# A change to a kernel

A Trainium2 kernel in Tile for eight cores. Each change is traced through the code before it is run; then its result is given, and at the end why.

## The inputs

From the reference program:

~~~python
kernel_name = 'mk_flamingo_gated_d2_seqx_r8_3d45a7'
~~~

The reference program's inputs, by name, type and shape, before any split over the cores:

~~~text
x: bfloat16 [8, 128, 512]
ctx_4096: bfloat16 [8, 128, 512]
mask_1x1xSxS2_ff0: bfloat16 [1, 1, 128, 128]
g_xattn: bfloat16 [2]
g_ffn: bfloat16 [2]
L0_ffn_W_base: bfloat16 [512, 512]
L0_ffn_b_base: bfloat16 [512]
L0_ffn_W_gate: bfloat16 [8, 512]
L0_ffn_A: bfloat16 [8, 16, 512]
L0_ffn_B: bfloat16 [8, 512, 16]
L1_xattn_Wq: bfloat16 [4096, 512]
L1_xattn_Wk: bfloat16 [1024, 512]
L1_xattn_Wv: bfloat16 [1024, 512]
L1_xattn_Wo: bfloat16 [512, 4096]
L1_xattn_q_norm_w: bfloat16 [128]
L1_xattn_k_norm_w: bfloat16 [128]
L1_ffn_lora_A: bfloat16 [8, 16, 512]
L1_ffn_lora_B: bfloat16 [8, 512, 16]
L1_ffn_W: bfloat16 [512, 512]
L1_ffn_bias: bfloat16 [512]
L1_ffn_lora_weights: bfloat16 [8]
~~~

## The kernel

This version passes the check below. Lines that stand in the diff are not repeated here, as marked.

~~~python
import numpy as np
import ml_dtypes
from concourse import mybir
BF = mybir.dt.bfloat16
F32 = mybir.dt.float32
ALU = mybir.AluOpType
ACT = mybir.ActivationFunctionType
AX = mybir.AxisListType
EPS = 1e-5
C8 = ("core_a", "core_b", "hbm")
RG = [list(range(8))]
def input_shard_spec():
    return {
        "x": (C8, None, None),
        "ctx_4096": (C8, None, None),
        "L0_ffn_W_base": (C8, None),
        "L0_ffn_W_gate": (C8, None),
        "L0_ffn_A": (C8, None, None),
        "L0_ffn_B": (None, C8, None),
        "L1_xattn_Wq": (C8, None),
        "L1_xattn_Wk": (C8, None),
        "L1_xattn_Wv": (C8, None),
        "L1_xattn_Wo": (None, C8),
        "L1_ffn_lora_B": (None, C8, None),
        "L1_ffn_W": (C8, None),
    }
def dft_tables():
    L, M = 128, 256
    t, s = np.arange(L), np.arange(M)
    T = {k: np.zeros((L, L)) for k in ("F1", "Fs", "C1", "C2", "VE1", "VE2", "VO1", "VO2", "WO", "IE1", "IE2", "IO1", "IO2")}
    ext = np.zeros((M, L))
    ext[s, np.minimum(s, L - 1)] = 1
    re = lambda f: np.cos(2 * np.pi * f * t / L)
    im = lambda f: -np.sin(2 * np.pi * f * t / L)
    rem = lambda f: np.cos(2 * np.pi * f * s / M) @ ext
    imm = lambda f: -np.sin(2 * np.pi * f * s / M) @ ext
    for k in range(64):
        fe, fo = 2 * k, 2 * k + 1
        z = 0.0 if k == 0 else 1.0
        w = 1.0 if k == 0 else 2.0
        T["F1"][:, k] = re(k)
        T["F1"][:, 64 + k] = re(64) if k == 0 else im(k)
        T["Fs"][:, k] = z * im(k)
        T["Fs"][:, 64 + k] = z * re(k)
        c, sn = np.cos(2 * np.pi * k * t / L), np.sin(2 * np.pi * k * t / L)
        T["C1"][k] = w / L * c
        T["C1"][64 + k] = np.cos(np.pi * t) / L if k == 0 else w / L * c
        T["C2"][k] = z * w / L * sn
        T["C2"][64 + k] = -z * w / L * sn
        T["VE1"][:, k] = rem(fe)
        T["VE1"][:, 64 + k] = rem(128) if k == 0 else imm(fe)
        T["VE2"][:, k] = z * imm(fe)
        T["VE2"][:, 64 + k] = z * rem(fe)
        T["VO1"][:, k] = rem(fo)
        T["VO1"][:, 64 + k] = imm(fo)
        T["VO2"][:, k] = imm(fo)
        T["VO2"][:, 64 + k] = rem(fo)
        T["WO"][:, k] = np.cos(2 * np.pi * fo * t / M)
        T["WO"][:, 64 + k] = -np.sin(2 * np.pi * fo * t / M)
        c, sn = np.cos(2 * np.pi * fe * t / M), np.sin(2 * np.pi * fe * t / M)
        T["IE1"][k] = w / M * c
        T["IE1"][64 + k] = np.cos(np.pi * t) / M if k == 0 else w / M * c
        T["IE2"][k] = -z * w / M * sn
        T["IE2"][64 + k] = z * w / M * sn
        c, sn = np.cos(2 * np.pi * fo * t / M), np.sin(2 * np.pi * fo * t / M)
        T["IO1"][k] = T["IO1"][64 + k] = 2 / M * c
# ... lines 67 to 72 stand in the diff
    T = dft_tables()
    table = np.concatenate([T[k] for k in ORDER], axis=1).astype(ml_dtypes.bfloat16)
    cdram = nc.inline_tensor(np.ascontiguousarray(table), name="cst_tables")
    out = outs[0]
    import contextlib
    es = contextlib.ExitStack()
    with es:
        sb = es.enter_context(tc.sbuf_pool(name="sb", bufs=1))
        wk = es.enter_context(tc.sbuf_pool(name="wk", bufs=2))
        ps = es.enter_context(tc.psum_pool(name="ps", bufs=1))
        def mm_tile(shape, dtype=F32, tag="bg", bufs=2):
            return ps.tile(shape, dtype, tag=tag, bufs=bufs, name=tag)
        ctxT_all = sb.tile([128, 8, 512], BF, name="ctxT_all")
        f0_all = sb.tile([128, 8, 388], BF, name="f0_all")
        f1_all = sb.tile([128, 8, 256], BF, name="f1_all")
        wq_all = [sb.tile([128, 8, 512], BF, name=f"wq_all{i}") for i in range(4)]
        wo_all = [sb.tile([128, 8, 512], BF, name=f"wo_all{i}") for i in range(4)]
        kT_all = sb.tile([128, 8, 128], BF, name="kT_all")
        v_all = sb.tile([128, 8, 128], BF, name="v_all")
        out_all = sb.tile([128, 8, 512], BF, name="out_all")
        shared = [ctxT_all, f0_all, f1_all, *wq_all, *wo_all, kT_all, v_all, out_all]
        cc = es.enter_context(tc.collective(replica_groups=RG, shared_outs=[s[:] for s in shared], sems=len(shared)))
        sems = {id(s): m for s, m in zip(shared, cc.sems)}
        def gather(dst, src):
            inc = cc.remote_dma_broadcast_einops(dst[:], src, remote_sem=sems[id(dst)], repeat="R p f -> S p R f")
            cc.wait_inc(sems[id(dst)], inc, acquire=[dst[:]])
        def a2a(dst, src):
            inc = cc.remote_dma_broadcast_einops(dst[:], src, remote_sem=sems[id(dst)], rearrange="R p S f -> S p R f")
            cc.wait_inc(sems[id(dst)], inc, acquire=[dst[:]])
        es.enter_context(tc.manual_schedule(engines={mybir.EngineType.PE, mybir.EngineType.DVE, mybir.EngineType.Activation, mybir.EngineType.Pool}))
        nc.scalar.preload_act_table_set("natural_log_exp_and_others")
        late = []
        I = {k: v[:] for k, v in ins.items()}
        def bcast(name):
            v = I[name].unsqueeze(0)
            return v.broadcast_to([128, v.shape[1]])
        def load(shape, name, src, eng, is_late=False):
            t = sb.tile(shape, BF, name=name)
            d = eng.dma_start(out=t[:], in_=src)
            if is_late:
                late.append((is_late, d))
            return t
        x = load([128, 512], "x", I["x"][0], nc.sync)
        ctx = load([128, 512], "ctx", I["ctx_4096"][0], nc.scalar)
        cst = sb.tile([128, len(ORDER), 128], BF, name="cst")
        cflat = cst[:].rearrange("p a b -> p (a b)")
        nc.sync.dma_start(out=cflat[:, 0:512], in_=cdram[:, 0:512])
        K = {k: cst[:, i, :] for i, k in enumerate(ORDER)}
        idt = sb.tile([128, 128], BF, name="idt")
        nc.gpsimd.memset(idt[:], 1.0)
        nc.gpsimd.affine_select(idt[:], idt[:], [[-1, 128]], ALU.is_equal, 0.0, base=0, channel_multiplier=1)
        ident = idt[:]
        epst = sb.tile([128, 1], F32, name="epst")
        nc.vector.memset(epst[:], EPS)
        onest = sb.tile([128, 128], BF, name="onest")
        nc.vector.memset(onest[:], 1.0)
        K["ones"] = onest[:]
        g4 = sb.tile([128, 4], BF, name="g4")
        nc.gpsimd.dma_start(out=g4[:, 0:2], in_=bcast("g_xattn"))
        nc.gpsimd.dma_start(out=g4[:, 2:4], in_=bcast("g_ffn"))
        f0r = sb.tile([81, 512], BF, name="f0r")
        nc.sync.dma_start(out=f0r[0:64, :], in_=I["L0_ffn_W_base"])
        nc.sync.dma_start(out=f0r[64:80, :], in_=I["L0_ffn_A"][0])
        nc.scalar.dma_start(out=f0r[80:81, :], in_=I["L0_ffn_W_gate"])
        b0 = load([64, 8, 16], "b0", I["L0_ffn_B"].rearrange("e o r -> o e r"), nc.scalar)
        nc.sync.dma_start(out=cflat[:, 512:], in_=cdram[:, 512:])
        wkr = load([128, 512], "wkr", I["L1_xattn_Wk"], nc.sync)
        wvr = load([128, 512], "wvr", I["L1_xattn_Wv"], nc.sync)
        qkn = sb.tile([128, 2], BF, name="qkn")
        nc.gpsimd.dma_start(out=qkn[:, 0:1], in_=I["L1_xattn_q_norm_w"].unsqueeze(1))
        nc.gpsimd.dma_start(out=qkn[:, 1:2], in_=I["L1_xattn_k_norm_w"].unsqueeze(1))
        wq = load([128, 4, 512], "wq", I["L1_xattn_Wq"].rearrange("(h p) d -> p h d", p=128), nc.sync, True)
        wo = load([128, 4, 512], "wo", I["L1_xattn_Wo"].rearrange("(c p) f -> p c f", p=128), nc.sync, 2)
        bias0 = load([128, 512], "bias0", bcast("L0_ffn_b_base"), nc.sync, 2)
        mask = load([128, 128], "mask", I["mask_1x1xSxS2_ff0"][0, 0], nc.sync, 2)
        a1 = load([128, 512], "a1", I["L1_ffn_lora_A"].rearrange("n r d -> (n r) d"), nc.sync, 2)
        w1r = load([64, 512], "w1r", I["L1_ffn_W"], nc.sync, 2)
        b1 = load([64, 8, 16], "b1", I["L1_ffn_lora_B"].rearrange("e o r -> o e r"), nc.sync, 2)
        cf = load([128, 1], "cf", I["L1_ffn_lora_weights"].unsqueeze(1).broadcast_to([8, 16]), nc.sync, 2)
        bias1 = load([128, 512], "bias1", bcast("L1_ffn_bias"), nc.sync, 2)
        def rsqrt_of(o, i, scale=1.0, bias=None):
            nc.scalar.activation(o, i, ACT.Ln, scale=scale, bias=epst[:, 0:1] if bias is None else bias)
            nc.scalar.activation(o, o, ACT.Exp, scale=-0.5)
        def stats(src):
            st = wk.tile([128, 6], F32, name="st")
            nc.vector.bn_stats(st[:], src)
            mv = wk.tile([128, 2], F32, name="mv")
            nc.vector.bn_aggr(mv[:], st[:])
            return mv
        def transposes(srcs, np_=128):
            tp = mm_tile([128, 4, 128], BF, tag="tr", bufs=1)
            for j, s_ in enumerate(srcs):
                nc.tensor.transpose(tp[:, j, 0:np_], s_, ident[0:np_, 0:np_])
            return tp
        def chunks(t, n=4):
            return [t[:, j * 128:(j + 1) * 128] for j in range(n)]
        B = {}
        def ctx_dft(n, f, tag, bufs):
            p_ = mm_tile([128, 512], tag=tag, bufs=bufs)
            nc.tensor.matmul(p_[:], K[f], ctx[:], start=True, stop=True)
            B[n] = sb.tile([128, 512], BF, name="s" + n)
            nc.scalar.copy(B[n][:], p_[:])
        def hold(level, after):
# ... lines 176 to 181 stand in the diff
        tp = transposes(chunks(ctx))
        mb = sb.tile([128, 1], BF, name="mb")
        nc.vector.tensor_copy(mb[:], mv[:, 0:1])
# ... lines 185 to 205 stand in the diff
            nc.scalar.activation(scr[:], src, ACT.Copy, accum_out=sm[:])
            nc.scalar.mul(sm[:], sm[:], -1.0 / 512)
            nc.scalar.activation(dst, src, ACT.Identity, bias=sm[:, 0:1])
# ... lines 209 to 226 stand in the diff
        nm = sb.tile([128, 4], F32, name="nm")
        for j in range(4):
# ... lines 229 to 276 stand in the diff
        nc.vector.reciprocal(tg[:], tg[:])
        nc.vector.tensor_scalar(tg[:], tg[:], -2.0, 1.0, ALU.mult, ALU.add)
        qk = sb.tile([128, 1], F32, name="qk")
        nc.vector.tensor_scalar(qk[:], qkn[:, 0:1], qkn[:, 1:2], 128.0 ** -0.5, ALU.mult, ALU.mult)
        at = mm_tile([128, 512], tag="acc", bufs=1)
        wpe = mm_tile([128, 512], tag="cr", bufs=3)
        nc.tensor.matmul(wpe[:], K["F1"], WT[:], start=True, stop=True)
        wpp = mm_tile([128, 512], tag="cr", bufs=3)
# ... lines 285 to 297 stand in the diff
        def ksq(hb):
            ksqs[hb] = wk.tile([128, 512], BF, name="ksq")
            nc.scalar.activation(ksqs[hb][:], kps[hb][:].rearrange("p a b -> p (a b)"), ACT.Square)
        def kssq(hb):
            sp = mm_tile([128, 512], tag="sm", bufs=1)
            nc.tensor.matmul(sp[:], K["ones"], ksqs[hb][:], start=True, stop=True)
            rks[hb] = wk.tile([128, 512], F32, name="rk")
            rsqrt_of(rks[hb][:], sp[:], scale=1.0 / 128)
        def kfin(hb):
            nc.vector.scalar_tensor_tensor(kT_m[:, 4 * hb:4 * hb + 4, :].rearrange("p a b -> p (a b)"), kps[hb][:].rearrange("p a b -> p (a b)"), qk[:, 0:1], rks[hb][:], ALU.mult, ALU.mult)
        vps = {}
        def pe_v0(hb, bs):
            if bs[0] == 0:
                vps[hb] = mm_tile([128, 4, 128])
            for b in bs:
                for j in range(4):
                    nc.tensor.matmul(vps[hb][:, b, :], ctxT_all[:, 4 * hb + b, j * 128:(j + 1) * 128], wvT[:, j, :], start=j == 0, stop=j == 3)
# ... lines 315 to 362 stand in the diff
        nc.vector.reciprocal(gs[:], gs[:])
        hw = sb.tile([128, 8, 16], BF, name="hw")
# ... lines 365 to 374 stand in the diff
        sx2 = sb.tile([128, 1], F32, name="sx2")
        nc.vector.scalar_tensor_tensor(x2[:], bp[:], sc0[:, 0:1], xpb[:], ALU.mult, ALU.add, accum_out=sx2[:])
        nc.vector.tensor_scalar(sx2[:], sx2[:], -1.0 / 512, None, ALU.mult)
# ... lines 378 to 386 stand in the diff
        x2T = sb.tile([128, 4, 128], BF, name="x2T")
        nc.vector.tensor_copy(x2T[:], tp[:])
        scr2 = wk.tile([128, 512], BF, name="scrx")
# ... lines 390 to 396 stand in the diff
        NG = len(G)
        st = [dict() for _ in G]
        def pe_q(g):
            i, h0, n = G[g]
            qp = st[g]["qp"] = mm_tile([128, n, 128])
# ... lines 402 to 415 stand in the diff
            for r in range(n):
                nc.tensor.matmul(sq[:, r:r + 1], st[g]["qs"][:, r, :], K["ones"][:, 0:1], start=True, stop=True)
            sp = st[g]["sp"] = mm_tile([128, n, 128], tag="cr", bufs=3)
            for r in range(n):
# ... lines 420 to 446 stand in the diff
            n = G[g][2]
            pt = st[g]["pt"] = mm_tile([128, n, 128], BF, tag="tr", bufs=1)
            for r in range(n):
# ... lines 450 to 466 stand in the diff
                nc.tensor.matmul(acc[:], st[g]["oT"][:, r, :], wo_all[i][:, h0 + r, :], start=g == 0 and r == 0, stop=g == NG - 1 and r == n - 1)
        f1st = {}
        def f1_c(which):
            n_, s_ = {"w1c": (64, w1r), "a1c": (128, a1)}[which]
            d_ = f1st[which] = sb.tile([n_, 512], BF, name=which)
            sm = wk.tile([n_, 1], F32, name="sm" + which)
# ... lines 473 to 552 stand in the diff
        om = sb.tile([128, 512], BF, name="om")
        nc.vector.scalar_tensor_tensor(om[:], op[:], rs3[:, 0:1], x3b[:], ALU.mult, ALU.add)
        gather(out_all, om[:])
        nc.sync.dma_start(out=out[:].rearrange("b t d -> t b d"), in_=out_all[:])
~~~

## The check

Each version is built for the chip and then run in the instruction-level simulator with its race detector on. The run must end, and the outputs must be finite and agree with the reference within bounds. A version can fail by a data race, a semaphore race, a deadlock, NaN or inf, wrong values, a read of memory that it has not written, or a refusal by the build. The simulator fills memory that was never written with NaN and refuses most reads of bytes that still belong to an earlier tile. Tile gives a tile its slot at its first write; tiles of one tag take their slots in the order in which the code first writes them, while other ready work may be reordered; a deadlock over slots is found when the kernel is built.

## Change 1, to the kernel above

~~~diff
--- before.py
+++ after.py
@@ -67,6 +67,64 @@
         T["IO2"][k] = -2 / M * sn
         T["IO2"][64 + k] = 2 / M * sn
     return T
+LAT = {("PE", "DVE"): 0.22, ("PE", "ACT"): 0.22, ("DVE", "PE"): 0.1, ("ACT", "PE"): 0.12, ("DVE", "ACT"): 0.15, ("ACT", "DVE"): 0.15, ("DVE", "POOL"): 0.25, ("POOL", "PE"): 0.15, ("ACT", "POOL"): 0.25}
+SLOTS = {"bg": 2, "cr": 3, "tr": 1, "sm": 1}
+def plan(groups, extra, ready, prefer=()):
+    ops = {}
+    def op(name, opts, deps=(), alloc=(), free=(), at=0.0):
+        ops[name] = dict(opts=opts, deps=list(deps), alloc=alloc, free=free, at=at)
+    for g, (i, h0, n) in enumerate(groups):
+        op(("q", g), [("PE", 0.24 * n)], alloc=("bg",), at=ready.get(("wq", i), 0.0))
+        op(("qT", g), [("ACT", 0.1 + 0.095 * n)], [("q", g)], free=("bg",))
+        op(("sq", g), [("DVE", 0.07 + 0.066 * n)], [("qT", g)])
+        op(("s", g), [("PE", 0.09 * n)], [("sq", g), ("qT", g)], alloc=("sm", "cr"), at=ready.get("k", 0.0))
+        op(("rq", g), [("ACT", 0.4)], [("s", g)], free=("sm",))
+        op(("stt", g), [("DVE", 0.22 + 0.4 * n)], [("s", g), ("rq", g)], free=("cr",))
+        op(("exp", g), [("ACT", 0.39 * n)], [("stt", g)])
+        fast = [("DVE", 0.12 + 0.165 * n)]
+        op(("pn", g), fast if g in prefer else [("POOL", 0.3 + 0.574 * n)], [("exp", g)])
+        op(("t", g), [("PE", 0.065 * n)], [("pn", g)], alloc=("tr",))
+        op(("pT", g), [("DVE", 0.07 + 0.066 * n)], [("t", g)], free=("tr",))
+        op(("v", g), [("PE", 0.065 * n)], [("pT", g)], alloc=("cr",), at=ready.get("v", 0.0))
+        op(("oT", g), [("ACT", 0.1 + 0.095 * n), ("DVE", 0.08 + 0.13 * n)], [("v", g)], free=("cr",))
+        op(("o", g), [("PE", 0.26 * n)], [("oT", g)], at=ready.get(("wo", i), 0.0))
+    for e in extra:
+        op(*e)
+    for g, (i, h0, n) in enumerate(groups):
+        for kind, nm in (("q", f"wq{i}"), ("o", f"wo{i}")):
+            if ("pe", nm) in ops:
+                ops[(kind, g)]["deps"].append(("pe", nm))
+    order, done, clock = [], {}, {}
+    slots = {k: [0.0] * n for k, n in SLOTS.items()}
+    held = {k: [] for k in SLOTS}
+    stage = {k: n for n, k in enumerate(("o", "oT", "v", "pT", "t", "pn", "exp", "stt", "rq", "s", "sq", "qT", "q"))}
+    todo = dict(ops)
+    while todo:
+        best = None
+        for name, o in todo.items():
+            if any(d not in done for d in o["deps"]):
+                continue
+            if any(len(held[a]) >= SLOTS[a] for a in o["alloc"]):
+                continue
+            if name[0] == "o" and name[1] > 0 and ("o", name[1] - 1) in todo:
+                continue
+            for e, dur in o["opts"]:
+                s = max([clock.get(e, 0.0), o["at"]] + [done[d][0] + (LAT.get((done[d][1], e), 0.1)) for d in o["deps"]] + [slots[a][0] + 0.1 for a in o["alloc"]])
+                key = (round(s, 2), name[1] if name[0] in stage else 50, stage.get(name[0], 50), s + dur)
+                if best is None or key < best[0]:
+                    best = (key, name, e, s, dur)
+        _, name, e, s, dur = best
+        o = todo.pop(name)
+        clock[e] = s + dur
+        done[name] = (s + dur, e)
+        for a in o["alloc"]:
+            slots[a].pop(0)
+            held[a].append(name)
+        for a in o["free"]:
+            held[a].pop(0)
+            slots[a].append(s + dur)
+        order.append((name, e, s, s + dur))
+    return order
 ORDER = ["F1", "Fs", "C1", "C2", "VE1", "VE2", "VO1", "VO2", "WO", "IE1", "IE2", "IO1", "IO2"]
 def kernel(tc, ins, outs):
     nc = tc.nc
@@ -176,6 +234,11 @@
             for l_, d_ in late:
                 if int(l_) == level:
                     tc.add_manual_dep(d_.ins, after.ins.name, mybir.DependencyInfo(mybir.DependencyClass.Sync, mybir.DependencyReason.DATA), reason="late load")
+        def spin(n, tag):
+            t_ = mm_tile([128, 512], tag=tag, bufs={"sm": 1, "cr": 3, "bg": 2}[tag])
+            for _ in range(n):
+                nc.tensor.matmul(t_[:, 0:128], onest[:], onest[:], start=True, stop=True)
+        spin(22, "sm")
         mv = stats(x[:])
         rs = wk.tile([128, 1], F32, name="rs")
         rsqrt_of(rs[:], mv[:, 1:2])
@@ -185,21 +248,21 @@
         Fr = sb.tile([128, 128], BF, name="Fr")
         nc.vector.tensor_scalar(Fr[:], K["F1"], rs[:, 0:1], None, ALU.mult)
         ctx_dft("B1", "F1", "cr", 3)
+        ctx_dft("B2", "Fs", "cr", 3)
         a0p = mm_tile([128, 512], tag="sm", bufs=1)
         nc.tensor.matmul(a0p[:, 0:1], Fr[:], mb[:], start=True, stop=True)
         A = mm_tile([128, 512], tag="cr", bufs=3)
         nc.tensor.matmul(A[:], Fr[:], x[:], start=True, stop=True)
         a0 = wk.tile([128, 1], F32, name="a0")
         nc.vector.tensor_copy(a0[:], a0p[:, 0:1])
-        ctx_dft("B2", "Fs", "cr", 3)
+        X1 = sb.tile([128, 512], BF, name="X1")
+        X2 = sb.tile([128, 512], BF, name="X2")
+        nc.vector.scalar_tensor_tensor(X1[:], A[:], a0[:, 0:1], B["B1"][:], ALU.subtract, ALU.mult)
+        nc.vector.scalar_tensor_tensor(X2[:], A[:], a0[:, 0:1], B["B2"][:], ALU.subtract, ALU.mult)
         ctxT_m = sb.tile([128, 512], BF, name="ctxT_m")
         ctc = nc.vector.tensor_copy(ctxT_m[:], tp[:].rearrange("p a b -> p (a b)"))
         hold(1, ctc)
         gather(ctxT_all, ctxT_m[:])
-        X1 = sb.tile([128, 512], BF, name="X1")
-        X2 = sb.tile([128, 512], BF, name="X2")
-        nc.vector.scalar_tensor_tensor(X1[:], A[:], a0[:, 0:1], B["B1"][:], ALU.subtract, ALU.mult)
-        nc.vector.scalar_tensor_tensor(X2[:], A[:], a0[:, 0:1], B["B2"][:], ALU.subtract, ALU.mult)
         def centre_act(dst, src, n, name):
             scr = sb.tile([n, 512], BF, name="scr" + name)
             sm = sb.tile([n, 1], F32, name="sm" + name)
@@ -209,18 +272,25 @@
         f0c = sb.tile([81, 512], BF, name="f0c")
         centre_act(f0c[:], f0r[:], 81, "f0")
         f0_m = sb.tile([128, 388], BF, name="f0_m")
-        tpb = mm_tile([128, 4, 128], BF, tag="sm", bufs=1)
+        tpb = mm_tile([128, 4, 128], BF, tag="acc", bufs=1)
         nc.tensor.transpose(tpb[:, 0, 0:64], b0[:].rearrange("o e r -> o (e r)"), ident[0:64, 0:64])
         cp = mm_tile([128, 4, 128], tag="cr", bufs=3)
         for j in range(4):
             nc.tensor.matmul(cp[:, j, :], X1[:, j * 128:(j + 1) * 128], K["C1"], start=j == 0, stop=False)
+        for j in range(4):
+            nc.tensor.matmul(cp[:, j, :], X2[:, j * 128:(j + 1) * 128], K["C2"], start=False, stop=j == 3)
         tp = transposes(chunks(f0c), 81)
-        for j in range(4):
-            nc.tensor.matmul(cp[:, j, :], X2[:, j * 128:(j + 1) * 128], K["C2"], start=False, stop=j == 3)
         nc.scalar.copy(f0_m[:, 324:388], tpb[:, 0, 0:64])
         f0e = nc.scalar.copy(f0_m[:, 0:324].rearrange("p (a b) -> p a b", a=4), tp[:, :, 0:81])
         hold(2, f0e)
         gather(f0_all, f0_m[:])
+        wkT = sb.tile([128, 4, 128], BF, name="wkT")
+        wvT = sb.tile([128, 4, 128], BF, name="wvT")
+        for d_, s_ in ((wkT, wkr), (wvT, wvr)):
+            tp = mm_tile([128, 4, 128], BF)
+            for j in range(4):
+                nc.tensor.transpose(tp[:, j, :], s_[:, j * 128:(j + 1) * 128], ident)
+            nc.scalar.copy(d_[:], tp[:])
         m9 = sb.tile([128, 4, 9], F32, name="m9")
         rep = sb.tile([128, 4, 128], F32, name="rep")
         ex = sb.tile([128, 4, 128], BF, name="ex")
@@ -229,48 +299,50 @@
             nc.vector.max(m9[:, j, 0:8], cp[:, j, :])
         nc.vector.tensor_scalar(nm[:], m9[:, :, 0], -1.0, None, ALU.mult)
         for j in range(4):
+            nc.scalar.activation(ex[:, j, :], cp[:, j, :], ACT.Exp, bias=nm[:, j:j + 1])
+        for j in range(4):
             nc.vector.match_replace(rep[:, j, :], m9[:, j, 0:8], cp[:, j, :], -3.0e38)
         nc.vector.tensor_reduce(m9[:, :, 8], rep[:], AX.X, ALU.max)
-        for j in range(4):
-            nc.scalar.activation(ex[:, j, :], cp[:, j, :], ACT.Exp, bias=nm[:, j:j + 1])
-        ctx_dft("VE1", "VE1", "bg", 2)
-        ctx_dft("VE2", "VE2", "bg", 2)
+        ctx_dft("VE1", "VE1", "cr", 3)
+        ctx_dft("VE2", "VE2", "cr", 3)
         dg = sb.tile([128, 4, 128], BF, name="dg")
         Wm = sb.tile([128, 4, 128], BF, name="Wm")
         s9 = sb.tile([128, 4], F32, name="s9")
         for j in range(4):
             nc.vector.scalar_tensor_tensor(Wm[:, j, :], cp[:, j, :], m9[:, j, 8:9], ex[:, j, :], ALU.is_ge, ALU.mult, accum_out=s9[:, j:j + 1])
         nc.vector.reciprocal(s9[:], s9[:])
-        for j in range(4):
-            nc.vector.tensor_scalar(dg[:, j, :], ident, s9[:, j:j + 1], None, ALU.mult)
-        wkT = sb.tile([128, 4, 128], BF, name="wkT")
-        wvT = sb.tile([128, 4, 128], BF, name="wvT")
-        tp = transposes(chunks(wkr))
-        nc.scalar.copy(wkT[:], tp[:])
-        ctx_dft("VO1", "VO1", "bg", 2)
-        ctx_dft("VO2", "VO2", "bg", 2)
+        ctx_dft("VO1", "VO1", "acc", 1)
+        for j in range(4):
+            if j < 2:
+                nc.vector.tensor_scalar(dg[:, j, :], ident, s9[:, j:j + 1], None, ALU.mult)
+            else:
+                nc.scalar.mul(dg[:, j, :], ident, s9[:, j:j + 1])
         kps = [mm_tile([128, 4, 128]) for _ in range(2)]
         def pe_k(hb, js):
             for j in js:
                 nc.tensor.matmul(kps[hb][:], wkT[:, j, :], ctxT_all[:, 4 * hb:4 * hb + 4, j * 128:(j + 1) * 128], start=j == 0, stop=j == 3)
-        def piece(dst, blocks, eng):
-            tp = transposes(blocks)
-            t_ = wk.tile([128, 512], BF, name="wT", bufs=8)
-            (nc.scalar.copy if eng == "act" else nc.vector.tensor_copy)(t_[:], tp[:].rearrange("p a b -> p (a b)"))
+        wTs = {}
+        def piece_t(dst, blocks):
+            wTs[id(dst)] = transposes(blocks)
+        def piece_e(dst, eng):
+            t_ = wk.tile([128, 512], BF, name="wT", bufs=5)
+            (nc.scalar.copy if eng == "ACT" else nc.vector.tensor_copy)(t_[:], wTs[id(dst)][:].rearrange("p a b -> p (a b)"))
             gather(dst, t_[:])
-        def wq_piece(i, eng):
-            piece(wq_all[i], [wq[:, i, j * 128:(j + 1) * 128] for j in range(4)], eng)
-        def wo_piece(h, eng):
-            piece(wo_all[h], [wo[:, c, h * 128:(h + 1) * 128] for c in range(4)], eng)
-        tp = transposes(chunks(wvr))
-        nc.scalar.copy(wvT[:], tp[:])
-        pe_k(0, (0,))
+        def wq_t(i):
+            piece_t(wq_all[i], [wq[:, i, j * 128:(j + 1) * 128] for j in range(4)])
+        def wo_t(h):
+            piece_t(wo_all[h], [wo[:, c, h * 128:(h + 1) * 128] for c in range(4)])
+        pe_k(0, (0, 1, 2, 3))
+        pe_k(1, (0,))
         wt = mm_tile([128, 4, 128], tag="cr", bufs=3)
         for j in range(4):
             nc.tensor.matmul(wt[:, j, :], Wm[:, j, :], dg[:, j, :], start=True, stop=True)
-        pe_k(0, (1,))
         WT = sb.tile([128, 512], BF, name="WT")
         nc.scalar.copy(WT[:], wt[:].rearrange("p a b -> p (a b)"))
+        wq_t(0)
+        piece_e(wq_all[0], "DVE")
+        pe_k(1, (1,))
+        ctx_dft("VO2", "VO2", "sm", 1)
         tg = sb.tile([128, 4], F32, name="tg")
         nc.scalar.activation(tg[:], g4[:], ACT.Exp, scale=2.0)
         nc.vector.tensor_scalar(tg[:], tg[:], 1.0, None, ALU.add)
@@ -285,13 +357,15 @@
         nc.tensor.matmul(wpp[:], K["WO"], WT[:], start=True, stop=True)
         wpo = sb.tile([128, 512], BF, name="wpo")
         nc.scalar.copy(wpo[:], wpp[:])
-        pe_k(0, (2, 3))
+        wpeb = sb.tile([128, 512], BF, name="wpeb")
         ys = []
-        for par, w_ in (("E", wpe), ("O", wpo)):
-            for q in ("1", "2"):
-                y = wk.tile([128, 512], BF, name="y", bufs=4)
-                nc.vector.tensor_tensor(y[:], w_[:], B["V" + par + q][:], ALU.mult)
-                ys.append((K["I" + par + q], y))
+        for w_, q in ((wpe, "E1"), (wpo, "O1"), (wpo, "O2"), (wpeb, "E2")):
+            y = wk.tile([128, 512], BF, name="y", bufs=4)
+            nc.vector.tensor_tensor(y[:], w_[:], B["V" + q][:], ALU.mult)
+            if q == "E1":
+                nc.scalar.copy(wpeb[:], wpe[:])
+            ys.append((K["I" + q], y))
+        pe_k(1, (2, 3))
         ksqs, rks = {}, {}
         kT_m = sb.tile([128, 8, 128], BF, name="kT_m")
         v_m = sb.tile([128, 8, 128], BF, name="v_m")
@@ -315,48 +389,49 @@
         def vfin(hb, eng):
             (nc.scalar.copy if eng == "act" else nc.vector.tensor_copy)(v_m[:, 4 * hb:4 * hb + 4, :], vps[hb][:])
         ksq(0)
-        wq_piece(0, "act")
-        for n in range(2):
-            nc.tensor.matmul(at[:], ys[n][0], ys[n][1][:], start=n == 0, stop=False)
+        wq_t(1)
         kssq(0)
-        for n in range(2, 4):
-            nc.tensor.matmul(at[:], ys[n][0], ys[n][1][:], start=False, stop=n == 3)
+        ksq(1)
+        for n in range(4):
+            nc.tensor.matmul(at[:], ys[n][0], ys[n][1][:], start=n == 0, stop=n == 3)
+        piece_e(wq_all[1], "ACT")
         xb = sb.tile([128, 512], BF, name="xb1")
         sx1 = sb.tile([128, 1], F32, name="sx1")
         nc.vector.scalar_tensor_tensor(xb[:], at[:], tg[:, 0:1], x[:], ALU.mult, ALU.add, accum_out=sx1[:])
-        pe_k(1, (0, 1))
         def act_rstd(name, src, s_):
-            nc.vector.tensor_scalar(s_[:], s_[:], -1.0 / 512, None, ALU.mult)
             scr = wk.tile([128, 512], BF, name="scrx")
             vs = sb.tile([128, 1], F32, name="vs" + name)
-            nc.scalar.activation(scr[:], src[:], ACT.Square, bias=s_[:, 0:1], accum_out=vs[:])
-            rsqrt_of(vs[:], vs[:], scale=1.0 / 512)
+            nc.scalar.activation(scr[:], src[:], ACT.Square, accum_out=vs[:])
+            eb = sb.tile([128, 1], F32, name="eb" + name)
+            nc.vector.scalar_tensor_tensor(eb[:], s_[:], -1.0 / 512 ** 2, s_[:], ALU.mult, ALU.mult)
+            nc.vector.tensor_scalar(eb[:], eb[:], EPS, None, ALU.add)
+            rsqrt_of(vs[:], vs[:], scale=1.0 / 512, bias=eb[:, 0:1])
             return vs
+        tp = mm_tile([128, 4, 128], BF, tag="cr", bufs=3)
+        for j in range(4):
+            nc.tensor.transpose(tp[:, j, :], xb[:, j * 128:(j + 1) * 128], ident)
         rs = act_rstd("1", xb, sx1)
-        tp = mm_tile([128, 4, 128], BF, tag="cr", bufs=3)
-        for j in range(4):
-            nc.tensor.transpose(tp[:, j, :], xb[:, j * 128:(j + 1) * 128], ident)
-        kfin(0)
         x1T = sb.tile([128, 4, 128], BF, name="x1T")
         nc.vector.tensor_copy(x1T[:], tp[:])
+        kssq(1)
+        kfin(0)
         xpb = sb.tile([128, 512], F32, name="xpb")
         nc.gpsimd.tensor_scalar(xpb[:], bias0[:], tg[:, 2:3], None, ALU.mult)
         nc.gpsimd.tensor_tensor(xpb[:], xpb[:], xb[:], ALU.add)
-        pe_k(1, (2,))
         hg = mm_tile([128, 8, 17], tag="cr", bufs=3)
         for j in range(4):
             nc.tensor.matmul(hg[:], x1T[:, j, :], f0_all[:, :, j * 81 + 64:j * 81 + 81], start=j == 0, stop=j == 3)
+        wq_t(2)
         g8 = wk.tile([128, 8], F32, name="g8")
         nc.vector.max(g8[:], hg[:, :, 16])
-        nb = wk.tile([128, 1], F32, name="nb")
-        nc.vector.tensor_scalar(nb[:], g8[:, 0:1], rs[:, 0:1], -1.0, ALU.mult, ALU.mult)
+        gl = wk.tile([128, 8], F32, name="gl")
+        nc.vector.tensor_scalar(gl[:], hg[:, :, 16], g8[:, 0:1], None, ALU.subtract)
         ge = wk.tile([128, 8], F32, name="ge")
-        nc.scalar.activation(ge[:], hg[:, :, 16], ACT.Exp, bias=nb[:, 0:1], scale=rs[:, 0:1])
+        nc.scalar.activation(ge[:], gl[:], ACT.Exp, scale=rs[:, 0:1])
         bp = mm_tile([128, 512], tag="acc", bufs=1)
         for j in range(4):
             nc.tensor.matmul(bp[:].rearrange("p (a b) -> p a b", a=8), x1T[:, j, :], f0_all[:, :, j * 81:j * 81 + 64], start=j == 0, stop=False)
-        pe_k(1, (3,))
-        ksq(1)
+        piece_e(wq_all[2], "ACT")
         gw = wk.tile([128, 8], F32, name="gw")
         gs = wk.tile([128, 1], F32, name="gs")
         nc.vector.scalar_tensor_tensor(gw[:], hg[:, :, 16], g8[:, 1:2], ge[:], ALU.is_ge, ALU.mult, accum_out=gs[:])
@@ -365,10 +440,15 @@
         nc.vector.scalar_tensor_tensor(hw[:], hg[:, :, 0:16], gs[:, 0:1], gw[:].unsqueeze(2).broadcast_to([128, 8, 16]), ALU.mult, ALU.mult)
         tp = mm_tile([128, 4, 128], BF, tag="cr", bufs=3)
         nc.tensor.transpose(tp[:, 0, :], hw[:].rearrange("p a b -> p (a b)"), ident)
-        kssq(1)
+        pe_v0(0, (0,))
+        kfin(1)
+        a2a(kT_all, kT_m[:])
         hwT = sb.tile([128, 128], BF, name="hwT")
         nc.vector.tensor_copy(hwT[:], tp[:, 0, :])
         nc.tensor.matmul(bp[:].rearrange("p (a b) -> p a b", a=8), hwT[:], f0_all[:, :, 324:388], start=False, stop=True)
+        pe_v0(0, (1, 2, 3))
+        vfin(0, "act")
+        pe_v0(1, (0, 1))
         sc0 = wk.tile([128, 1], F32, name="sc0")
         nc.vector.tensor_tensor(sc0[:], rs[:], tg[:, 2:3], ALU.mult)
         x2 = sb.tile([128, 512], F32, name="x2")
@@ -378,9 +458,6 @@
         xb2 = sb.tile([128, 512], BF, name="xb2")
         nc.vector.tensor_scalar(xb2[:, 0:256], x2[:, 0:256], sx2[:, 0:1], None, ALU.add)
         nc.scalar.activation(xb2[:, 256:512], x2[:, 256:512], ACT.Identity, bias=sx2[:, 0:1])
-        wq_piece(1, "act")
-        kfin(1)
-        a2a(kT_all, kT_m[:])
         tp = mm_tile([128, 4, 128], BF, tag="cr", bufs=3)
         for j in range(4):
             nc.tensor.transpose(tp[:, j, :], xb2[:, j * 128:(j + 1) * 128], ident)
@@ -390,7 +467,12 @@
         eps1 = sb.tile([128, 1], F32, name="eps1")
         nc.scalar.activation(scr2[:], xb2[:], ACT.Square, accum_out=eps1[:])
         nc.vector.tensor_scalar(eps1[:], eps1[:], EPS / 512, EPS * EPS, ALU.mult, ALU.add)
+        pe_v0(1, (2, 3))
+        vfin(1, "act")
+        a2a(v_all, v_m[:])
         x2b = sb.tile([128, 512], F32, name="x2b")
+        nc.gpsimd.tensor_scalar(x2b[:], bias1[:], tg[:, 3:4], None, ALU.mult)
+        nc.gpsimd.tensor_tensor(x2b[:], x2b[:], x2[:], ALU.add)
         acc = mm_tile([128, 512], tag="acc", bufs=1)
         G = [(i, 4 * hb, 4) for i in range(4) for hb in range(2)]
         G = G[:-1] + [(3, 4, 2), (3, 6, 2)]
@@ -402,14 +484,16 @@
             for r in range(n):
                 for j in range(4):
                     nc.tensor.matmul(qp[:, r, :], wq_all[i][:, h0 + r, j * 128:(j + 1) * 128], x2T[:, j, :], start=j == 0, stop=j == 3)
-        def dve_q(g):
-            n = G[g][2]
-            st[g]["qT"] = wk.tile([128, n, 128], BF, name="qT")
-            nc.vector.tensor_copy(st[g]["qT"][:], st[g]["qp"][:])
-        def act_sq(g):
-            n = G[g][2]
-            st[g]["qs"] = wk.tile([128, n, 128], BF, name="qs")
-            nc.scalar.activation(st[g]["qs"][:], st[g]["qp"][:], ACT.Square)
+        def evac(eng, d_, s_):
+            (nc.scalar.copy if eng == "ACT" else nc.vector.tensor_copy)(d_, s_)
+        def do_qT(g, eng):
+            n = G[g][2]
+            st[g]["qT"] = wk.tile([128, n, 128], BF, name="qT", bufs=3)
+            evac(eng, st[g]["qT"][:], st[g]["qp"][:])
+        def do_sq(g):
+            n = G[g][2]
+            st[g]["qs"] = wk.tile([128, n, 128], BF, name="qs", bufs=3)
+            nc.vector.tensor_tensor(st[g]["qs"][:], st[g]["qT"][:], st[g]["qT"][:], ALU.mult)
         def pe_s(g):
             i, h0, n = G[g]
             sq = st[g]["sq"] = mm_tile([128, 512], tag="sm", bufs=1)
@@ -420,27 +504,27 @@
                 nc.tensor.matmul(sp[:, r, :], st[g]["qT"][:, r, :], kT_all[:, h0 + r, :], start=True, stop=True)
         def act_rq(g):
             n = G[g][2]
-            rq = st[g]["rq"] = wk.tile([128, n], F32, name="rq")
+            rq = st[g]["rq"] = wk.tile([128, n], F32, name="rq", bufs=6)
             rsqrt_of(rq[:], st[g]["sq"][:, 0:n], scale=1.0 / 128, bias=eps1[:, 0:1])
         def dve_s(g):
             n = G[g][2]
-            s = st[g]["s"] = wk.tile([128, n, 128], F32, name="s")
+            s = st[g]["s"] = wk.tile([128, n, 128], F32, name="s", bufs=3)
             for r in range(n):
                 nc.vector.scalar_tensor_tensor(s[:, r, :], st[g]["sp"][:, r, :], st[g]["rq"][:, r:r + 1], mask[:], ALU.mult, ALU.add)
-            nx = st[g]["nx"] = wk.tile([128, n], F32, name="nx")
+            nx = st[g]["nx"] = wk.tile([128, n], F32, name="nx", bufs=6)
             nc.vector.tensor_reduce(nx[:], s[:], AX.X, ALU.max, negate=True)
         def act_exp(g):
             n = G[g][2]
-            p = st[g]["p"] = wk.tile([128, n, 128], BF, name="p")
-            den = st[g]["den"] = wk.tile([128, n], F32, name="den")
+            p = st[g]["p"] = wk.tile([128, n, 128], BF, name="p", bufs=4)
+            den = st[g]["den"] = wk.tile([128, n], F32, name="den", bufs=6)
             for r in range(n):
                 nc.scalar.activation(p[:, r, :], st[g]["s"][:, r, :], ACT.Exp, bias=st[g]["nx"][:, r:r + 1], accum_out=den[:, r:r + 1])
-        def norm(g):
-            n = G[g][2]
-            pn = st[g]["pn"] = wk.tile([128, n, 128], BF, name="pn")
-            rd = wk.tile([128, n], F32, name="rd")
+        def norm(g, eng):
+            n = G[g][2]
+            pn = st[g]["pn"] = wk.tile([128, n, 128], BF, name="pn", bufs=6)
+            rd = wk.tile([128, n], F32, name="rd", bufs=6)
             nc.vector.reciprocal(rd[:], st[g]["den"][:])
-            e_ = nc.gpsimd if g < NG - 3 else nc.vector
+            e_ = nc.gpsimd if eng == "POOL" else nc.vector
             for r in range(n):
                 e_.tensor_scalar(pn[:, r, :], st[g]["p"][:, r, :], rd[:, r:r + 1], None, ALU.mult)
         def pe_t(g):
@@ -450,17 +534,17 @@
                 nc.tensor.transpose(pt[:, r, :], st[g]["pn"][:, r, :], ident)
         def dve_t(g):
             n = G[g][2]
-            st[g]["pT"] = wk.tile([128, n, 128], BF, name="pT")
+            st[g]["pT"] = wk.tile([128, n, 128], BF, name="pT", bufs=3)
             nc.vector.tensor_copy(st[g]["pT"][:], st[g]["pt"][:])
         def pe_v(g):
             i, h0, n = G[g]
             ot = st[g]["ot"] = mm_tile([128, n, 128], tag="cr", bufs=3)
             for r in range(n):
                 nc.tensor.matmul(ot[:, r, :], v_all[:, h0 + r, :], st[g]["pT"][:, r, :], start=True, stop=True)
-        def act_v(g):
-            n = G[g][2]
-            st[g]["oT"] = wk.tile([128, n, 128], BF, name="oT")
-            nc.scalar.copy(st[g]["oT"][:], st[g]["ot"][:])
+        def do_v(g, eng):
+            n = G[g][2]
+            st[g]["oT"] = wk.tile([128, n, 128], BF, name="oT", bufs=3)
+            evac(eng, st[g]["oT"][:], st[g]["ot"][:])
         def pe_o(g):
             i, h0, n = G[g]
             for r in range(n):
@@ -473,80 +557,60 @@
             nc.vector.tensor_reduce(sm[:], s_[:], AX.X, ALU.add)
             nc.vector.tensor_scalar(sm[:], sm[:], -1.0 / 512, None, ALU.mult)
             nc.vector.tensor_scalar(d_[:], s_[:], sm[:, 0:1], None, ALU.add)
-        def f1_b():
-            tp = transposes([b1[:].rearrange("o e r -> o (e r)")], 64)
+        def f1_bt():
+            f1st["tp"] = transposes([b1[:].rearrange("o e r -> o (e r)")], 64)
+        def f1_be():
             cf2 = sb.tile([128, 1], F32, name="cf2")
             nc.vector.tensor_scalar(cf2[:], cf[:], 2.0, None, ALU.mult)
             b1T = f1st["b1T"] = sb.tile([128, 64], BF, name="b1T")
-            nc.vector.tensor_scalar(b1T[:], tp[:, 0, 0:64], cf2[:, 0:1], None, ALU.mult)
+            nc.vector.tensor_scalar(b1T[:], f1st["tp"][:, 0, 0:64], cf2[:, 0:1], None, ALU.mult)
         def f1_mm():
-            fp = mm_tile([128, 4, 64], tag="cr", bufs=3)
+            fp = f1st["fp"] = mm_tile([128, 4, 64], tag="cr", bufs=3)
             for j in range(4):
                 nc.tensor.matmul(fp[:, j, :], f1st["a1c"][:, j * 128:(j + 1) * 128], f1st["b1T"][:], start=True, stop=False)
                 nc.tensor.matmul(fp[:, j, :], f1st["w1c"][:, j * 128:(j + 1) * 128], ident[0:64, 0:64], start=False, stop=True)
+        def f1_e():
             f1_m = sb.tile([128, 256], BF, name="f1_m")
-            nc.scalar.copy(f1_m[:], fp[:].rearrange("p a b -> p (a b)"))
+            nc.scalar.copy(f1_m[:], f1st["fp"][:].rearrange("p a b -> p (a b)"))
             gather(f1_all, f1_m[:])
-        def on(f, g):
-            if 0 <= g < NG:
-                f(g)
-        def lag(it, normal, short):
-            return [g for g in range(NG) if it == g + (short if g >= NG - 3 else normal)]
-        for it in range(NG + 5):
-            on(pe_s, it - 1)
-            on(act_rq, it - 1)
-            if it == 0:
-                f1_c("w1c")
-                pe_q(0)
-                act_sq(0)
-                dve_q(0)
-                pe_v0(0, (0, 1, 2, 3))
-                vfin(0, "act")
-                pe_v0(1, (0, 1, 2, 3))
-                vfin(1, "act")
-                a2a(v_all, v_m[:])
-                wq_piece(2, "act")
-                f1_c("a1c")
-                continue
-            on(act_exp, it - 2)
-            for g in lag(it, 4, 3):
-                pe_t(g)
-                dve_t(g)
-            on(dve_s, it - 1)
-            on(pe_q, it)
-            for g in lag(it, 4, 3):
-                pe_v(g)
-            on(act_sq, it)
-            on(dve_q, it)
-            for g in lag(it, 4, 3):
-                act_v(g)
-            for g in lag(it, 5, 4):
-                pe_o(g)
-            on(norm, it - 2)
-            if it == 1:
-                wo_piece(0, "act")
-                wq_piece(3, "act")
-                nc.gpsimd.tensor_scalar(x2b[:], bias1[:], tg[:, 3:4], None, ALU.mult)
-                nc.gpsimd.tensor_tensor(x2b[:], x2b[:], x2[:], ALU.add)
-            if it == 2:
-                wo_piece(1, "dve")
-                wo_piece(2, "dve")
-            if it == 3:
-                wo_piece(3, "dve")
-                f1_b()
-                f1_mm()
+        extra = []
+        for name, at_ in (("wo0", 0.5), ("wq3", 1.0), ("wo1", 3.0), ("wo2", 5.0), ("wo3", 7.0)):
+            extra.append((("pt", name), [("PE", 0.26)], (), ("tr",), (), at_))
+            extra.append((("pe", name), [("ACT", 0.48), ("DVE", 0.34)], (("pt", name),), (), ("tr",), at_))
+        extra += [
+            (("f1", "w1c"), [("DVE", 1.3)], (), (), (), 0.0),
+            (("f1", "a1c"), [("DVE", 1.3)], (("f1", "w1c"),), (), (), 0.0),
+            (("f1", "bt"), [("PE", 0.1)], (), ("tr",), (), 8.0),
+            (("f1", "be"), [("DVE", 0.3)], (("f1", "bt"),), (), ("tr",), 8.0),
+            (("f1", "mm"), [("PE", 0.7)], (("f1", "be"), ("f1", "a1c")), ("cr",), (), 8.0),
+            (("f1", "e"), [("ACT", 0.27)], (("f1", "mm"),), (), ("cr",), 8.0),
+        ]
+        ready = {("wq", 2): 2.0, ("wq", 3): 8.0, "k": 1.0, "v": 5.0, ("wo", 0): 6.0, ("wo", 1): 12.0, ("wo", 2): 15.0, ("wo", 3): 18.0}
+        dst = {f"wo{i}": wo_all[i] for i in range(4)}
+        dst.update({f"wq{i}": wq_all[i] for i in range(4)})
+        run = {
+            "q": lambda g, e: pe_q(g), "qT": do_qT, "sq": lambda g, e: do_sq(g), "s": lambda g, e: pe_s(g),
+            "rq": lambda g, e: act_rq(g), "stt": lambda g, e: dve_s(g), "exp": lambda g, e: act_exp(g), "pn": norm,
+            "t": lambda g, e: pe_t(g), "pT": lambda g, e: dve_t(g), "v": lambda g, e: pe_v(g), "oT": do_v, "o": lambda g, e: pe_o(g),
+            "pt": lambda n, e: (wq_t if n[1] == "q" else wo_t)(int(n[2])), "pe": lambda n, e: piece_e(dst[n], e),
+            "f1": lambda n, e: {"w1c": lambda: f1_c(n), "a1c": lambda: f1_c(n), "bt": f1_bt, "be": f1_be, "mm": f1_mm, "e": f1_e}[n](),
+        }
+        for (kind, arg), eng, t0, t1 in plan(G, extra, ready, (3, 6, NG - 1)):
+            run[kind](arg, eng)
         xb3 = sb.tile([128, 512], BF, name="xb3")
         sx3 = sb.tile([128, 1], F32, name="sx3")
         nc.vector.scalar_tensor_tensor(xb3[:], acc[:], tg[:, 1:2], x2[:], ALU.mult, ALU.add, accum_out=sx3[:])
         rs3 = act_rstd("3", xb3, sx3)
         x3b = sb.tile([128, 512], F32, name="x3b")
         nc.vector.scalar_tensor_tensor(x3b[:], acc[:], tg[:, 1:2], x2b[:], ALU.mult, ALU.add)
+        spin(8, "bg")
         tp = mm_tile([128, 4, 128], BF, tag="cr", bufs=3)
         for j in range(4):
             nc.tensor.transpose(tp[:, j, :], xb3[:, j * 128:(j + 1) * 128], ident)
         x3T = sb.tile([128, 4, 128], BF, name="x3T")
         nc.vector.tensor_copy(x3T[:], tp[:])
         nc.vector.tensor_tensor(rs3[:], rs3[:], tg[:, 3:4], ALU.mult)
+        spin(5, "bg")
         op = mm_tile([128, 512], tag="cr", bufs=3)
         for j in range(4):
             nc.tensor.matmul(op[:].rearrange("p (a b) -> p a b", a=8), x3T[:, j, :], f1_all[:, :, j * 64:(j + 1) * 64], start=j == 0, stop=j == 3)
~~~

### Trace

1. Hunks in order.
 - Adds `plan`, a greedy list scheduler with PSUM counts `SLOTS` (bg 2, cr 3, tr 1, sm 1).
 - Adds `spin` (PE writes to sm, later bg).
 - Moves B2 ahead of a0p, and X1 and X2 ahead of the ctxT copy; moves `tpb` to tag acc.
 - Moves the wkT/wvT transposes to bg; VE1/VE2 go to cr, VO1 to acc, VO2 to sm.
 - Splits `dg` between DVE and ACT.
 - Splits `piece` into `piece_t`/`piece_e`, with `wT` cut from 8 to 5 bufs.
 - Adds `wpeb`, new `act_rstd` algebra and `gl`; moves the v work earlier.
 - Gives the attention tiles explicit bufs (qT 3, qs 3, s 3, p 4, pn 6, pT 3, oT 3).
 - Replaces the fixed loop by `for (kind, arg), eng, t0, t1 in plan(...)`.

2. PSUM banks: bg 2 + cr 3 + tr 1 + sm 1 + acc 1 = 8, which fits. The sm order is spin, a0p, VO2, kssq(0), kssq(1); each predecessor's reader is written before the next first write. The acc order is tpb, VO1, at, bp, acc, with the same property.

3. The cr order is B1, B2, A, cp, VE1, VE2, wt, wpe, wpp. cp takes B1's slot, VE1 takes B2's, and VE2 takes A's after X2. wt follows the VE1 copy. In bg, kps[0] and kps[1] follow the two weight transposes, vps[0] follows `kfin(0)`, and vps[1] follows `kfin(1)`, which is written before `pe_v0(1, (0, 1))`. No cycle here.

4. Accumulation: cp keeps `start=j == 0` on the first matmul only. The Trainium skill's PSUM page says a clear covers the whole bank and later unflagged matmuls overwrite where bits are clear, so C1 for j=1..3 overwrites and C2 adds. The transposes moved out of the middle use another bank.

5. `act_rstd`: `s_` is now the raw sum, `eb` = EPS − (sum/512)², and Ln sees Σx²/512 + eb, so variance plus EPS. `gl` gives exp(rs·(hg − max)), as before. E2 through bf16 `wpeb` is only a rounding. `spin` reads `onest`, written by `nc.vector.memset`, and its output is never read.

6. Does `plan` itself finish? `stt`, `rq`, `qT`, `oT`, `pT`, `pe`, `be` and `e` free slots without taking any, so PSUM progress is always possible. Emission respects PSUM counts. It does not count SBUF bufs: `alloc` never names qT, s, p, pT or oT. Can an emitted write need a slot whose last reader is emitted later, behind it on the same engine? PE, DVE, ACT and Pool are under `manual_schedule`, so code order is each queue's order. The plan has to be run.

7. NG = 9; groups 0–6 have n=4, groups 7 and 8 have n=2. Durations for n=4: q .96, qT .48, sq .334, s .36, rq .4, stt 1.82, exp 1.56, Pool pn 2.596, t .26, pT .334, v .26, o 1.04. First trips:
 - DVE: w1c 0–1.3, a1c 1.4–2.7.
 - PE: q0 .1–1.06, q1 to 2.02, q2 to 2.98, q3 to 3.94, s0 to 4.3, q4 to 5.26, s1 to 5.62, q5 to 6.58, s2 to 6.94, `pt wo0` to 7.2.
 - ACT: qT0 1.28, qT1 2.24, qT2 3.2, qT3 4.16 (after s0), qT4 5.48 (after s1), qT5 6.8 (after s2).
 The three qT slots are respected.

8. `pt wo0` holds tr until `pe wo0`, whose key carries 50 and loses ties: it lands on ACT 11.2–11.68. tr is reusable at 11.78, just before t0 (11.84), so `pt wq3` takes it. `pe wq3` runs on DVE 13.17–13.51. At 13.61 t0 beats `pt wo1` (0 against 50).

9. From here a pattern holds: when pT(g) ends, v(g) and the next tr user become ready together. v(g) wins, then t(g+1) beats `pt wo1` if its pn is ready.
 - t1 16.30; oT0 on DVE 16.72–17.32; o0 17.42–18.46.
 - v1 18.46, t2 18.72; oT1 on ACT 18.94–19.42; o1 19.54–20.58.
 - v2 20.58, t3 20.84; oT2 on DVE 21.06–21.66.
 - pT3 ends near 22.0; v3 22.1, t4 22.36; oT3 on ACT 22.58–23.06.
 - pn5 on Pool ends 24.03; pT4 24.05–24.38; v4 24.48, t5 24.74–25.0.
 So `wo1` has not yet been transposed. o2 is group (1, 0, 4) and has dep `("pe", "wo1")`, so neither o2 nor anything later in `o` is emitted.

10. The next stretch.
 - s8 23.56–23.74, and rq8 on ACT 23.96–24.36, since ACT was free from 23.46.
 - exp6 on ACT 24.36–25.92, then exp7 25.92–26.70.
 - DVE: stt7 24.38–25.40, oT4 25.40–26.00, pT5 26.00–26.34, pn6 (in `prefer`) 26.34–27.12.
 - PE: v5 26.44–26.70. t6 cannot start before 27.22, so `pt wo1` finally runs at 26.70–26.96.

11. Now oT tiles 2, 3 and 4 fill `bufs=3`, all unread because o2 is not emitted. oT5 is ready at 26.70 + .22 = 26.92. ACT is free from 26.70 and DVE only from 27.12, so oT5 goes to ACT at 26.92–27.40. `pe wo1` is ready at 26.96 + .22 = 27.18. DVE takes stt8 at 27.12 first, running to 28.14. The cheapest place left for `pe wo1` is ACT at 27.40; exp8 must wait for stt8. `pe wo1` is thus emitted on ACT after oT5.

12. The cycle:
 - oT5's first write on ACT needs oT2's slot.
 - oT2's last reader is `pe_o(2)`, which reads `wo_all[1]`.
 - `wo_all[1]` is filled by `gather(dst, t_[:])` inside `piece_e(wo_all[1], "ACT")`.
 - That copy stands behind oT5 on ACT.
 A remote core cannot break it: all cores run the same order and each must contribute its wo1 block.

13. Is the ACT choice fragile? `pe wo1` on DVE would need a start at or below 27.12, but its transpose ends at 26.96 and needs .22. The key compares start first, so stt8 (27.12) precedes 27.18. oT5 before `pe wo1` rests on 26.92 against 27.18. Both margins exceed the rounding to 0.01.

14. Remaining places: p, pn, rq, nx and den at 4 or 6 are not exceeded up to this point. `nc.scalar.mul(dg[:, j, :], ident, s9[:, j:j + 1])` passes a [128,1] pointer operand; the ScalarE page allows a per-partition scale, though whether the builder's `mul` wrapper accepts it is not shown. Lines 315–362 do not bear on the oT cycle.

15. Weighing: the early reorderings close, the algebra closes, and PSUM slots close. The one fault is the planner's blindness to the three oT buffers, which puts oT5 ahead of the wo1 evacuation on ACT. The order is computed at build time, so it occurs on every run, and a slot cycle is found when the kernel is built. The forecast is a deadlock; the residual doubt is an arithmetic slip in the hand-run plan.

Verdict before the run: it deadlocks (chance of passing: 14 in 100).

### Result

The version deadlocked.

~~~text
concourse.bass_interp.DeadlockException: Deadlock detected!
Tile oT_1010 (needed by I-1011, InstTensorCopy from kernel.py::488) is waiting for a slot of tag 'oT' (without tag= or offset=, a tile's tag is its name) of pool 'wk' (bufs=3); all of that tag's slots are held by oT_929, oT_950, oT_964.
If the tiles on a line above must be live at the same time, raise bufs= for their tag or give some of them another tag.
Core 0, ins I-1029, InstTensorTensor from kernel.py::496 deadlocked waiting for instruction I-1011, InstTensorCopy from kernel.py::488 to start in instruction I-1029
Core 0, ins I-1035, InstTensorTensor from kernel.py::496 deadlocked waiting for instruction I-1029, InstTensorTensor from kernel.py::496 to start in instruction I-1035
Core 0, ins I-1037, InstMatmult from kernel.py::501 deadlocked waiting for instruction I-1029, InstTensorTensor from kernel.py::496 to complete in instruction I-1037
Core 0, ins I-1038, InstMatmult from kernel.py::501 deadlocked waiting for instruction I-1029, InstTensorTensor from kernel.py::496 to complete in instruction I-1038
Core 0, ins I-1038, InstMatmult from kernel.py::501 deadlocked waiting for instruction I-1037, InstMatmult from kernel.py::501 to start in instruction I-1038
Core 0, ins I-1039, InstMatmult from kernel.py::501 deadlocked waiting for instruction I-1037, InstMatmult from kernel.py::501 to start in instruction I-1039
Core 0, ins I-1040, InstMatmult from kernel.py::501 deadlocked waiting for ins
~~~

## Trying a fix

Tile oT_1010, written by copy I-1011, waits for one of three oT slots held by oT_929, oT_950 and oT_964. `plan` does not count oT. Recounted, `f1 bt` takes tr at 11.78, being shorter than `pt wq3`; `pt wq3` runs at 23.53 and `pt wo1` at 26.41. The holders are oT2 to oT4; oT5 goes to DVE at 26.15. Behind it stand I-1029 and I-1035, the squares of groups 6 and 7. Scores I-1037 and I-1038 of group 6 need I-1029 and precede o2 on PE (27.19 against 27.55), but o2 frees oT2. The last line is cut. `bufs=3` in `do_v` is one short. A fourth slot keeps the planned order. SBUF looks nearly full, so the equal-sized pn tag gives up one of six.

~~~diff
--- before.py
+++ after.py
@@ -522,5 +522,5 @@
         def norm(g, eng):
             n = G[g][2]
-            pn = st[g]["pn"] = wk.tile([128, n, 128], BF, name="pn", bufs=6)
+            pn = st[g]["pn"] = wk.tile([128, n, 128], BF, name="pn", bufs=5)
             rd = wk.tile([128, n], F32, name="rd", bufs=6)
             nc.vector.reciprocal(rd[:], st[g]["den"][:])
@@ -544,5 +544,5 @@
         def do_v(g, eng):
             n = G[g][2]
-            st[g]["oT"] = wk.tile([128, n, 128], BF, name="oT", bufs=3)
+            st[g]["oT"] = wk.tile([128, n, 128], BF, name="oT", bufs=4)
             evac(eng, st[g]["oT"][:], st[g]["ot"][:])
         def pe_o(g):
~~~

With four slots oT5 needs only oT1's, freed by o1, and oT6 comes well after o2. With five pn slots, pn5 needs t0's, emitted about 8 units earlier. The qT, qs, s, p, pT and wT counts hold in the same recount. The two tags trade 1 KiB per partition, so the SBUF total is unchanged. The remaining risk is a race or value fault that the deadlock hid. Chance of passing: 84 in 100.

The patched version passed the check.

The pass confirms that a fourth `oT` slot removes the cycle, and that `pn` at five suffices. It does not show that the SBUF total needed the trade, which is a guess; not run on a chip. "Scores I-1037 and I-1038" is wrong: line 501 is the `K["ones"]` row-sum matmul of `pe_s`. The fault is cured for this order; `plan` still ignores SBUF tags such as `qT`, `s` and `p`.

## Why change 1 failed

Under `manual_schedule` code order is each listed engine's order, so a tile's write deadlocks when the readers that could free a slot for it all stand behind it, on the same engine or through the waits of other engines. Here the squares of group 6 stand behind oT5's copy on DVE, and the matmuls that read them stand ahead of o2 on PE. `plan` avoids this by emitting the write after the op that frees the slot, but for the PSUM tags only. Before the change `bufs=2` sufficed. The fixed loop wrote `oT` of a group after `pe_o` of the group two back, except for groups 6 and 7. Their ACT copies came just before that `pe_o`, which waited on PE for nothing behind them. Each `wo_piece` stood ahead of its readers.

On a chip. The build stops while the instructions are being ordered, so no program exists and nothing reaches a chip.

The trace in hindsight. Step 6 asked about a last reader behind the write on the same engine only, while here the `oT` readers are on PE and the write is on DVE; steps 11 and 12 reached a cycle over the `oT` slots, but not the one that was built, because the hand-run plan slipped.

Step 8, "`pt wq3` takes it", is false. At 11.78 `bt` (`at` 8.0) ties, and its `s + dur` is 11.88 against 12.04, so `bt` goes first. At 13.17 DVE then runs `be`, not `pe wq3`, and t0 starts at 13.57, not 13.61.

Step 10, "s8 23.56–23.74", is false as well: the message has `do_sq` instructions emitted after the blocked copy. Step 9's clocks hold up to `pn5`. From its `pT4`, which the printed `plan` puts at 22.84–23.17, the clocks through step 13 are false, as are "both margins". Step 11's "oT5 goes to ACT", step 12's "behind oT5 on ACT" and step 15's "ahead of the wo1 evacuation on ACT" are false. The printed `plan` puts `pe wo1` on ACT at 26.92 and oT5 on the other engine, DVE, so neither stands behind the other.

Step 14's doubt about `nc.scalar.mul` is settled: the failing build got past that line, and the patched version passed with it.

To carry over. Where a build-time planner fixes the emission order, check that every tag with limited `bufs=`, SBUF tiles as well as PSUM, is either counted or has enough slots for that order, and follow low-priority work that a tile's last reader depends on.
